# A change to a kernel

A Trainium2 kernel in raw Bass. Each change is traced through the code before it is run; then its result is given, and at the end why.

## The inputs

The reference program's inputs, by name, type and shape:

~~~text
x: float32 [8, 256, 256]
ctx_2048: float32 [8, 64, 256]
mask_Bx1xSxS2_ff0: float32 [8, 1, 256, 64]
mask_BxS2_ik0: int32 [8, 64]
L0_xattn_Wq: float32 [256, 256]
L0_xattn_bq: float32 [256]
L0_xattn_Wk: float32 [256, 64]
L0_xattn_bk: float32 [64]
L0_xattn_Wv: float32 [256, 64]
L0_xattn_bv: float32 [64]
L0_xattn_Wo: float32 [256, 256]
L0_xattn_bo: float32 [256]
L0_xattn_gamma: float32 [256]
L0_xattn_beta: float32 [256]
L1_xattn_q_w: float32 [256, 256]
L1_xattn_q_b: float32 [256]
L1_xattn_kv_w: float32 [256, 512]
L1_xattn_kv_b: float32 [512]
L1_xattn_out_w: float32 [256, 256]
L1_xattn_out_b: float32 [256]
L1_xattn_postnorm_w: float32 [256]
L1_xattn_mlp_w1: float32 [256, 1024]
L1_xattn_mlp_b1: float32 [1024]
L1_xattn_mlp_w2: float32 [1024, 256]
L1_xattn_mlp_b2: float32 [256]
L2_xattn_w_q: float32 [256, 256]
L2_xattn_w_k: float32 [256, 256]
L2_xattn_w_v: float32 [256, 256]
L2_xattn_w_o: float32 [256, 256]
L2_xattn_alpha: float32 []
L3_xattn_ln1_scale: float32 [256]
L3_xattn_ln1_offset: float32 [256]
L3_xattn_wq1: float32 [256, 2048]
L3_xattn_bq1: float32 [2048]
L3_xattn_wk1: float32 [256, 2048]
L3_xattn_bk1: float32 [2048]
L3_xattn_wv1: float32 [256, 2048]
L3_xattn_bv1: float32 [2048]
L3_xattn_wo1: float32 [2048, 256]
L3_xattn_bo1: float32 [256]
L3_xattn_bias_k1: float32 [1, 1, 16, 128]
L3_xattn_bias_v1: float32 [1, 1, 16, 128]
L3_xattn_ln2_scale: float32 [256]
L3_xattn_ln2_offset: float32 [256]
L3_xattn_wq2: float32 [256, 2048]
L3_xattn_bq2: float32 [2048]
L3_xattn_wk2: float32 [256, 2048]
L3_xattn_bk2: float32 [2048]
L3_xattn_wv2: float32 [256, 2048]
L3_xattn_bv2: float32 [2048]
L3_xattn_wo2: float32 [2048, 256]
L3_xattn_bo2: float32 [256]
L3_xattn_bias_k2: float32 [1, 1, 16, 128]
L3_xattn_bias_v2: float32 [1, 1, 16, 128]
L3_xattn_ln_mlp_scale: float32 [256]
L3_xattn_ln_mlp_offset: float32 [256]
L3_xattn_w_fc1: float32 [256, 1024]
L3_xattn_b_fc1: float32 [1024]
L3_xattn_w_fc2: float32 [1024, 256]
L3_xattn_b_fc2: float32 [256]
~~~

## The kernel

This version passes the check below. Parts that the changes do not touch are left out, as marked.

~~~python
from contextlib import ExitStack
import numpy as np
import concourse.bass as bass
from concourse import mybir
F32 = mybir.dt.float32
I32 = mybir.dt.int32
F32R = mybir.dt.float32r
BF16 = mybir.dt.bfloat16
ALU = mybir.AluOpType
ACT = mybir.ActivationFunctionType
X = mybir.AxisListType.X
PARTS = ((0, 0), (0, 1), (1, 0))
STACKED = ((0, 0), (0, 1), (1, 0), (1, 1), (0, 2), (2, 0))
STACK = len(STACKED)
STACK_DMAS = 2 * STACK
MASK_ROW = STACK * 16
MAX_ROW = MASK_ROW + 1
STACK_ROWS = MAX_ROW + 2
P = 128
D = 256
KT = D // P
B = 8
S = 256
SC = 64
QT_B = S // P
NQ = B * QT_B
T = B * S
# ... lines 28 to 32 left out
H1, D1 = 16, 16
QUADS, PIECES, UNITS = H1 // 4, 5, 2 * H1
KEYS1 = S + SC
# ... lines 36 to 38 left out
F = 1024
FT = F // P
CH = 512
NCH = T // CH
QC = CH // P
# ... lines 44 to 63 left out
class Steps:
    def __init__(self, sem, name, steps):
        self.sem, self.steps, self.per, self.k = sem(name), list(steps), len(steps), 0
        assert len(set(self.steps)) == self.per, name
    def now(self, i, step):
        return (i + 1) * self.per + (self.steps.index(step) + 1)
    def prev(self, i, step):
        return i * self.per + (self.steps.index(step) + 1)
    def end(self, iterations):
        return (iterations + 1) * self.per
    def did(self, step):
        assert self.steps[self.k % self.per] == step, (step, self.steps[self.k % self.per])
        self.k += 1
        return 1
class Tally:
    def __init__(self, sem, name, per, owned):
        self.sem, self.per, self.seed = sem(name), per, per + 1
        owned.append(self)
    def at(self, i, k=0):
        return i * self.per + (k + 1 + self.seed)
    def end(self, iterations):
        return self.at(iterations, -1)
class LaterTally(Tally):
    def __init__(self, earlier, iterations, per):
        self.sem, self.per, self.seed = earlier.sem, per, earlier.end(iterations)
# ... lines 89 to 93 left out
def build(nc, io, out):
    ctx = ExitStack()
    with ctx:
        def sem(name):
            return ctx.enter_context(nc.semaphore(name))
        def sb(name, shape, dt=F32, where=ctx):
            return where.enter_context(nc.sbuf_tensor(name, shape, dt))
# ... lines 101 to 124 left out
        early = ExitStack()
# ... lines 126 to 130 left out
        mask1 = sb("mask1", [P, B * SC], where=attn01)
# ... lines 132 to 148 left out
        y0 = sb("y0", [P, D], where=l0)
        st0 = sb("st0", [P, 6], where=l0)
        mv0 = [sb(f"mv0_{t}", [P, 4], where=l0) for t in range(2)]
        xn0 = [sb(f"xn0_{t}", [P, D], where=l0) for t in range(2)]
        xg0 = sb("xg0", [P, D], where=l0)
        l0.close()
        l1 = ExitStack()
        stack = lambda name, t, keys: sb(f"{name}1_{t}", [STACK_ROWS, H1, keys], BF16, where=l1)
        qs1, ks1 = ([stack(name, t, keys) for t in (1, 2)] for name, keys in (("qs", S), ("ks", KEYS1)))
        pT1 = [[sb(f"pT1_{t}_{r}", [P, 2 * S], where=l1) for r in range(PIECES)] for t in range(2)]
        vt1 = [sb(f"vt1_{t}", [P, 3, H1, 2 * D1], where=l1) for t in range(2)]
        oT1 = sb("oT1", [P, QUADS, S], where=l1)
        ao1 = sb("ao1", [P, QT_B, D], where=l1)
# ... lines 162 to 172 stand in the diff
        l1p = ExitStack()
        tc1 = sb("tc1", [P, KT, C], where=l1p)
        pc1 = sb("pc1", [P, 3, KT, C], BF16, where=l1p)
        l1p.close()
        mp1 = sb("mp1", [QT_B * H1, 2, P], BF16, where=l1)
        y1 = sb("y1", [P, QT_B, D], where=l1)
# ... lines 179 to 195 left out
        m1 = mlp_tiles(1, xT[:, 0, :].rearrange("p (k f) -> p k f", k=KT), xT[:, 1, :].rearrange("p (f d) -> p f d", f=FT), mlp1)
# ... lines 197 to 257 left out
        ppe = Steps(sem, "prep_pe", ["k0", "v0", "v1"])
        pdv = Steps(sem, "prep_dve", ["ones", "k0", "v0", "m1", "v1"])
# ... lines 260 to 265 left out
        E0 = tallies("l0_pe", own_pe, q=1, scores=4, turned_a=4, turned_b=4, values=4, heads=4, heads_turned=2, projected=2, normed_turned=2)
        A0 = tallies("l0_act", own_act, q_high=1, heads_out=4, weights=4, high=4, heads_turned=2, normed_turned=2)
        D0t = tallies("l0_dve", own_dve, q_low=1, masked=4, maxima=4, inverse=2, heads=2, sums=2, stats=2,
                      mean=2, eps=2, normed=2)
        G0s = tallies("l0_pool", own_pool, k_high=1, k_low=1, shifted=4, root=2, scaled=2, rows=2, bias=2)
        E1 = tallies("l1_pe", own_pe, k_ctx=1, q=1, k=1, v=1, scores=UNITS, max_turned=1, pieces=QUADS * PIECES, heads=QUADS,
                     heads_back=2, heads_turned=1, projected=1, normed_turned=1)
        A1 = tallies("l1_act", own_act, q=1, k=1, q_high=1, k_high=1, v=1, max_high=1, weights=QUADS * PIECES, heads=QUADS,
                     heads_turned=1, normed_turned=1, k_ctx=1, k_ctx_high=1)
        D1t = tallies("l1_dve", own_dve, maxima=UNITS, max_low=1, inverse=2, heads=2, sums=1, squares=2,
                      mean=1, normed=1)
        G1 = tallies("l1_pool", own_pool, k_ctx_rest=1, k_ctx_mid=1, k_ctx_low=1, rows=2, values_zero=2, values_ones=2, q_rest=1, k_rest=1, q_mid=1, k_mid=1, q_low=1, k_low=1, values=1,
                     mask=1, bias=1, root=1)
        dma_part = [sem(f"stored_parts_{t}") for t in range(2)]
        dma_part_ctx = sem("stored_parts_ctx")
        dma_stack = [sem(f"loaded_stacks_{t}") for t in range(3)]
        dma_max = sem("loaded_maxima")
        dma_rows = sem("loaded_rows")
        def mlp_counts(earlier, iterations, **names):
            return {k: LaterTally(earlier[name], 1 if name.startswith("k_ctx") else iterations, per)
                    for k, (name, per) in names.items()}
        EM = [mlp_counts(E1, B, up=("scores", FT), down=("heads", QC), turned=("heads_back", QC))]
        AM = [mlp_counts(A1, B, gelu=("weights", FT), h_high=("heads", FT), xc=("heads_turned", QC), wa_high=("q_high", 4))]
        DM = [mlp_counts(D1t, B, h_low=("maxima", FT), wa_low=("inverse", 4), wb_high=("squares", 4), x_high=("sums", 1),
                         stats=("heads", QC), mean=("mean", QC), eps=("normed", QC), normed=("max_low", QC))]
        DM[0].update(mlp_counts(G1, B, first=("k_ctx_rest", QC), rows=("k_ctx_mid", QC)))
        GM = [mlp_counts(G1, B, x_low=("q_low", 1), wb_low=("k_low", 4), root=("root", QC), xb=("bias", QC))]
        for of, steps in ((EM, dict(up=FT, down=QC, turned=QC)), (AM, dict(gelu=FT, h_high=FT, xc=QC, wa_high=4)),
                          (DM, dict(h_low=FT, wa_low=4, wb_high=4, x_high=1, stats=QC, mean=QC, eps=QC, normed=QC, first=QC, rows=QC)),
                          (GM, dict(x_low=1, wb_low=4, root=QC, xb=QC))):
# ... lines 296 to 330 left out
        def settle(eng):
            eng.nop(nofuse=True)
# ... lines 333 to 348 left out
        SLOT = ("U U k h K U U V U U Q U q U P U P U N U P U n P U P U B0 U P U B1 b0 U P P U V b1 U P U P P U P U T U t P U P P "
                "U U J h h U P U V j U U W w P U U P r m V M P P h").split()
        assert [SLOT.count(x) for x in "UPVh"] == [UNITS, QUADS * PIECES, QUADS, QUADS]
        OF_BATCH = dict(U=1, P=0, Q=3, K=3, W=1, T=-1, J=-1, N=-2, M=1, q=3, k=3, w=1, t=-1, j=-1, n=-2, m=1, r=-1,
# ... lines 353 to 362 stand in the diff
                        out.append((step, quad // QUADS, quad % QUADS))
                elif in_range(n + OF_BATCH[step]) and not (step in "QKqk" and n + OF_BATCH[step] < EARLY):
                    out.append((step, n + OF_BATCH[step], k))
            return out
# ... lines 367 to 379 left out
        def _(sp):
# ... lines 381 to 384 left out
            sp.dma_start(xT[:, :, 0:S], io["xT"][:, :, 0:S]).then_inc(dma_xT0, 16)
            sp.dma_start(w1[:, :], io["w1"]).then_inc(dma_w1, 16)
            sp.dma_start(xT[:, :, S:T], io["xT"][:, :, S:T]).then_inc(dma_xT, 16)
            sp.dma_start(xr[:, :, :], x_rows).then_inc(dma_x, 16)
            sp.dma_start(alpha[:, :], io["alpha"].partition_broadcast(P)).then_inc(dma_rowv, 16)
            sp.dma_start(row1[:, :, :], io["rows"][0:len(ROWS) - 3, :].partition_broadcast(P)).then_inc(dma_rowv, 16)
            sp.dma_start(row3[:, :, :], io["rows"][len(ROWS) - 3:, :].partition_broadcast(P)).then_inc(dma_rowv, 16)
            def wait(t, i, k=0):
                sp.wait_ge(t.sem, t.at(i, k))
                settle(sp)
            def rows1(tiles):
                for t in tiles:
                    sp.dma_start(qs1[t][MASK_ROW:MASK_ROW + 1, :, :], oz1[0:H1, 0:S]).then_inc(dma_rows, 16)
                    sp.dma_start(ks1[t][MASK_ROW:MASK_ROW + 1, :, 0:S], oz1[2 * H1:3 * H1, 0:S]).then_inc(dma_rows, 16)
                    sp.dma_start(ks1[t][MAX_ROW:MAX_ROW + 2, :, :], oz1[0:2 * H1, :]).then_inc(dma_rows, 16)
            def store1(i):
                for kind, d in (("q", q_parts), ("k", k_parts)):
                    wait(G1[f"{kind}_low"], i)
                    sp.dma_start(d[i, :, :, 0:S].rearrange("c p n -> p c n"),
                                 pt1[kind][i % 2][:, :, :, :].rearrange("p c k n -> p (c k) n")).then_inc(dma_part[i % 2], 16)
            def store_ctx1():
                wait(G1["k_ctx_low"], 0)
                for n in range(3 * KT):
                    sp.dma_start(k_parts[:, n, :, S:KEYS1].rearrange("b p n -> p b n"),
                                 pc1[:, n // KT, n % KT, :].rearrange("p (b n) -> p b n", b=B)
                                 ).then_inc(dma_part_ctx, 16)
            def load1(i):
                if i >= 3:
                    wait(E1["pieces"], i - 3, -1 + QUADS * PIECES)
# ... lines 414 to 416 left out
                for n, (a, b) in enumerate(STACKED):
                    rows = slice(n * D1, (n + 1) * D1)
                    for o, d, c in ((qs1, q_parts, a), (ks1, k_parts, b)):
                        sp.dma_start(o[i % 3][rows, :, :].rearrange("d h n -> d (h n)"),
                                     d[i, KT * c:KT * (c + 1), :, :].rearrange("k (d h) n -> (k d) (h n)", h=H1)).then_inc(dma_stack[i % 3], 16)
            def load_maxima1(i):
                wait(A1["max_high"], i)
# ... lines 424 to 429 left out
            wait(G1["rows"], 0, 1)
# ... lines 431 to 480 left out
        def _(pe):
# ... lines 482 to 502 left out
            def wait(t, i, k=0):
                pe.wait_ge(t.sem, t.at(i, k))
# ... lines 505 to 554 left out
                last.then_inc(E0["heads"].sem, 1)
            def normed_turned0(i, c):
                wait(D0t["normed"], i, c)
                if c == 0 and i + 2 < B:
                    wait(D0t["q_low"], i + 2)
                for kt in range(KT):
                    last = tr(ps[:, 7, kt * P:(kt + 1) * P], xn0[c][:, kt * P:(kt + 1) * P], ident)
                last.then_inc(E0["normed_turned"].sem, 1)
            def heads_turned0(i, c):
                wait(D0t["heads"], i, c)
                wait(A0["normed_turned"], i, c - 1)
                if i == c == 0:
                    wait(D0t["q_low"], 1)
                for kt in range(KT):
                    last = tr(ps[:, 7, kt * P:(kt + 1) * P], ao0[:, kt * P:(kt + 1) * P], ident)
                last.then_inc(E0["heads_turned"].sem, 1)
            def projected0(i, c):
                wait(A0["heads_turned"], i, c)
                for kt in range(KT):
                    last = mm(ps[:, 7, 0:D], aoT0[:, kt, :], wt(w0, W0, "wo")[:, kt, :], start=kt == 0, stop=kt == KT - 1)
                last.then_inc(E0["projected"].sem, 1)
            def project1(i, name, bank):
                for half in range(2):
                    for kt in range(KT):
                        x = xT[:, kt, i * S:(i + 1) * S]
                        lhs, rhs = ((x[:, half * P:(half + 1) * P], wt(w1, W1, "wv")[:, kt, :]) if name == "v" else
                                    (wt(w1, W1, "w" + name)[:, kt, half * P:(half + 1) * P], x))
                        last = mm(ps[:, bank, half * S:(half + 1) * S], lhs, rhs, start=kt == 0, stop=kt == KT - 1)
                last.then_inc(E1[name].sem, 1)
            def early1(i):
# ... lines 585 to 600 stand in the diff
                        wait(D0t["q_low"], 0)
                        pe.wait_ge(dma_xT, 16)
                    elif i:
                        wait(D0t["sums"], i - 2, 0)
# ... lines 605 to 609 left out
                elif step == "T":
                    if i == k == 0:
                        wait(A1["k_ctx"], 0)
                        pe.wait_ge(pdv.sem, pdv.now(0, "v0"))
                    turn0(i, k)
                elif step == "V":
# ... lines 616 to 635 stand in the diff
                    pe.wait_ge(pdv.sem, pdv.now(0, "v1"))
                h, t = u // 2, u % 2
                mm(ps[:, u % 2, 0:KEYS1], qs1[i % 3][0:MASK_ROW + 1, h, t * P:(t + 1) * P], ks1[i % 3][0:MASK_ROW + 1, h, :],
                   start=True, stop=True).then_inc(E1["scores"].sem, 1)
            def piece1(i, p):
                g, r = p // PIECES, p % PIECES
                if p == 0:
                    pe.wait_ge(dma_max, 64 * (i + 1))
                    if i == 0:
                        pe.wait_ge(pdv.sem, pdv.now(0, "v1"))
                wait(A1["weights"], i, p - 3)
# ... lines 647 to 656 left out
                last.then_inc(E1["pieces"].sem, 1)
            def values1(i, g):
                pT = pT1[(QUADS * i + g) % 2]
                wait(A1["heads"], i, g - 1)
                wait(A1["weights"], i, g * PIECES + 4)
                if g == 0:
                    wait(G1["values"], i)
                    wait(A1["v"], i)
# ... lines 665 to 669 left out
                last.then_inc(E1["heads"].sem, 1)
            def heads_back1(i, t):
                wait(A1["heads"], i, QUADS - 1)
                for g in range(QUADS):
                    last = tr(ps[:, 6 + t, g * P:(g + 1) * P], oT1[:, g, t * P:(t + 1) * P], ident)
                last.then_inc(E1["heads_back"].sem, 1)
            def turn_rows1(step, rows, bank):
# ... lines 677 to 679 left out
                last.then_inc(E1[step].sem, 1)
            def projected1(i):
                wait(A1["heads_turned"], i)
# ... lines 683 to 685 left out
                                  start=kt == 0, stop=kt == KT - 1)
                last.then_inc(E1["projected"].sem, 1)
            def maxima_turned1(i):
                wait(A1["v"], i)
# ... lines 690 to 697 stand in the diff
                        unit1(i, k)
                    elif move == "P":
                        piece1(i, k)
                    elif move == "V":
                        values1(i, k)
                    elif move == "Q":
                        if in_range(n):
                            wait(D1t["max_low"], n)
                        elif in_range(n + 2):
# ... lines 707 to 712 stand in the diff
                            wait(A1["k"], n + 2)
                        project1(i, "k", 6)
                    elif move == "N":
                        if in_range(n + 3):
                            wait(A1["q"], n + 3)
# ... lines 718 to 721 left out
                    elif move == "B0":
                        if in_range(n + 3):
                            wait(A1["k"], n + 3)
# ... lines 725 to 727 left out
                    elif move == "B1":
                        if in_range(n - 2):
                            wait(A1["normed_turned"], n - 2)
                        else:
                            wait(A1["q"], n + 3)
                        heads_back1(i, 1)
                    elif move == "T":
                        wait(D1t["heads"], i, 1)
                        turn_rows1("heads_turned", ao1, 6)
                    elif move == "W":
                        if in_range(n - 1):
                            wait(D1t["heads"], n - 1, 1)
# ... lines 740 to 746 left out
            def mlp_turn(i, t, bank=None):
                wait(DM[1]["normed"], i, t)
                wait(AM[1]["xc"], i, t - (2 if bank is None else 1))
                bank = 6 + t % 2 if bank is None else bank
                for kt in range(KT):
                    last = tr(ps[:, bank, kt * P:(kt + 1) * P], hnm[t % 2][:, kt * P:(kt + 1) * P], ident)
                last.then_inc(EM[1]["turned"].sem, 1)
# ... lines 754 to 768 left out
            def move2(move, k):
# ... lines 770 to 809 left out
                elif move == "T":
# ... lines 811 to 813 left out
                    tr(ps[0:SC, 0, 0:P], p2[k % 2][:, :], ident).then_inc(E2["weights_turned"].sem, 1)
                elif move == "O":
                    wait(A2["weights_turned"], k)
                    wait(D2["rows"], k - 1)
                    mm(ps[:, 1, 0:D], pT2[k % 2][:, :], v2[:, k // QT_B, :], start=True, stop=True).then_inc(E2["out"].sem, 1)
            def mlp_down(m, w, i, first):
                tiles = (first, first + 1)
                for t in tiles:
                    wait(DM[m]["rows"], i, t - QC)
# ... lines 823 to 837 left out
            def mlp_products(m, w):
                for i in range(NCH):
                    for f in range(FT):
                        mlp_up(m, w, i, f)
# ... lines 842 to 849 stand in the diff
            pe.wait_ge(D1t["normed"].sem, D1t["normed"].end(B))
            mlp_products(0, m1)
            for h in range(STEPS2):
                for move, k in step2(NCH, h):
# ... lines 854 to 921 left out
                def wait(t, i, k):
                    pe.wait_ge(t.sem, t.at(i, k + a * B * t.per))
# ... lines 924 to 930 left out
                    last.then_inc(E3["normed"].sem, 1)
# ... lines 932 to 1002 left out
                    pe.wait_ge(D3t["rows"].sem, attn_end(D3t["rows"], 0))
# ... lines 1004 to 1014 left out
        def _(act):
# ... lines 1016 to 1021 left out
            def wait(t, i, k=0):
                act.wait_ge(t.sem, t.at(i, k))
# ... lines 1024 to 1040 left out
            def own1(i, kind, bank):
                wait(E1[kind], i)
                if i:
                    wait(G1[f"{kind}_low"], i - 1)
                for mt in range(KT):
                    last = copy(t1[kind][:, mt, :], ps[:, bank, mt * S:(mt + 1) * S], bias=pvec(f"L1_b{kind}", mt))
                last.then_inc(A1[kind].sem, 1)
                wait(A1[kind], i)
                if i >= 2:
                    act.wait_ge(dma_part[i % 2], 32 * (i // 2))
                copy(pt1[kind][i % 2][:, 0, :, :], t1[kind][:, :, :]).then_inc(A1[f"{kind}_high"].sem, 1)
# ... lines 1052 to 1054 left out
            def turned0(i, u):
                wait(E0["values"], i, u - 2)
                for half, name in ((0, "a"), (1, "b")):
                    wait(E0[f"turned_{name}"], i, u)
                    last = copy(pT0[u % 2][:, 4 * half:4 * half + 4, :], ps[:, 4 + half, :].rearrange("p (k n) -> p k n", k=4))
                last.then_inc(A0["high"].sem, 1)
            def heads_out0(i, u):
                wait(E0["values"], i, u)
                wait(E0["heads"], i, u - 2)
                copy(oT0[u % 2][:, :], ps[:, 5, 0:2 * P]).then_inc(A0["heads_out"].sem, 1)
            def normed_columns0(i, c):
                wait(E0["normed_turned"], i, c)
# ... lines 1067 to 1069 left out
                last.then_inc(A0["normed_turned"].sem, 1)
            def heads_columns0(i, c):
                wait(E0["heads_turned"], i, c)
                wait(E0["projected"], i, c - 1)
                for kt in range(KT):
                    last = copy(aoT0[:, kt, :], ps[:, 7, kt * P:(kt + 1) * P], bias=pvec("L0_bv", kt))
                last.then_inc(A0["heads_turned"].sem, 1)
            for step, i, k in steps0("Q1 O0 C1 N-2 H-1 O1 E2 C2 E3 O2 N-1 C3 H0 E4 O3 E5 C4"):
# ... lines 1078 to 1080 left out
                        keys_ctx1()
                elif step == "C":
                    turned0(i, k)
                elif step == "E":
# ... lines 1085 to 1097 stand in the diff
                wait(E1["pieces"], i, p)
                if quad >= 2:
                    wait(E1["heads"], i, g - 2)
                exp(pT1[quad % 2][r][:, :], ps[:, 2 + (QUADS * PIECES * i + p) % 3, :], scale=SCALE1).then_inc(A1["weights"].sem, 1)
            def heads1(i, g):
                wait(E1["heads"], i, g)
                if i and g == 0:
                    wait(E1["heads_back"], i - 1, 1)
                copy(oT1[:, g, :], ps[:, 5, 0:S]).then_inc(A1["heads"].sem, 1)
            def columns1(step, i, bank, o, **scaled):
                wait(E1[step], i)
                for kt in range(KT):
                    last = copy(o(kt), ps[:, bank, kt * S:(kt + 1) * S], **{name: pvec(v, kt) for name, v in scaled.items()})
                last.then_inc(A1[step].sem, 1)
            def values1(i):
                wait(E1["v"], i)
                if i >= 2:
                    wait(E1["heads"], i - 2, QUADS - 1)
                if i == 0:
                    wait(G1["values_ones"], 0, 1)
                copy(vt1[i % 2][:, 0:2, :, 0:D1], ps[:, 7, :].rearrange("p (t h d) -> p t h d", t=QT_B, h=H1)
                     ).then_inc(A1["v"].sem, 1)
            def maxima_high1(i):
                wait(E1["max_turned"], i)
# ... lines 1122 to 1129 stand in the diff
                        weights1(i, k)
                    elif move == "h":
                        heads1(i, k)
                    elif move == "q":
                        own1(i, "q", 7)
                    elif move == "k":
                        own1(i, "k", 6)
                    elif move == "n":
                        columns1("normed_turned", i, 7, lambda kt: nT[:, kt, i * S:(i + 1) * S], scale="L1_norm")
                    elif move == "t":
                        if i:
# ... lines 1141 to 1146 stand in the diff
            def mlp_columns(i, t, bank=None):
                wait(EM[1]["turned"], i, t)
                wait(GM[1]["x_low"], i - 1)
                for kt in range(KT):
                    last = copy(xc3[:, kt, t * P:(t + 1) * P], ps[:, 6 + t % 2 if bank is None else bank, kt * P:(kt + 1) * P],
                                pvec("lnm_o", kt), pvec("lnm_s", kt))
                last.then_inc(AM[1]["xc"].sem, 1)
            def move2(move, k):
# ... lines 1155 to 1165 left out
                elif move == "w":
                    wait(E2["values_out"], 0, k)
                    copy(v2[:, 4 * k:4 * k + 4, :].rearrange("p b n -> p (b n)"), ps[0:SC, 6:8, :].rearrange("p k n -> p (k n)"),
                         scale=alpha[0:SC, :]).then_inc(A2["values_out"].sem, 1)
# ... lines 1170 to 1180 left out
                elif move == "c":
                    wait(E2["weights_turned"], k)
                    wait(E2["out"], k - 2)
                    copy(pT2[k % 2][:, :], ps[0:SC, 0, 0:P]).then_inc(A2["weights_turned"].sem, 1)
# ... lines 1185 to 1187 left out
            def mlp_gelu(m, w, loaded, func):
# ... lines 1189 to 1192 left out
                for i in range(NCH):
                    for f in range(FT):
                        wait(EM[m]["up"], i, f)
                        wait(DM[m]["h_low"], i, f - 2)
                        nc.scalar.activation(w["hf"][f % 2][:, :], ps[:, f % 2, :], func, bias=fvec(m, f)
                                             ).then_inc(AM[m]["gelu"].sem, 1)
# ... lines 1199 to 1206 stand in the diff
            act.wait_ge(E1["normed_turned"].sem, E1["normed_turned"].end(B))
            act.wait_ge(D1t["normed"].sem, D1t["normed"].end(B))
            mlp_gelu(0, m1, dma_m1, ACT.Gelu_apprx_tanh)
            for h in range(STEPS2):
                for move, k in step2(NCH, h):
# ... lines 1212 to 1257 left out
                def wait(t, i, k):
                    act.wait_ge(t.sem, t.at(i, k + a * B * t.per))
# ... lines 1260 to 1265 left out
                    last.then_inc(A3["normed"].sem, 1)
# ... lines 1267 to 1309 left out
                    act.wait_ge(D3t["rows"].sem, attn_end(D3t["rows"], 0))
# ... lines 1311 to 1318 left out
        def _(dve):
# ... lines 1320 to 1341 left out
                    last = v.tensor_scalar(vbd[:, :, hf, D0:D0 + 1], ones[:, 0:B * G0].unsqueeze(2), const("half", hf), None, ALU.mult)
                last.then_inc(pdv.sem, pdv.did("v0"))
            def mask_row0():
                v.tensor_scalar(mask1[:, :], maski[:, :], 0.0, MASKED, ALU.is_equal, ALU.mult).then_inc(pdv.sem, pdv.did("m1"))
            def values_ctx1():
                dve.wait_ge(ppe.sem, ppe.now(0, "v1"))
                for e in range(2):
                    heads = vc1[:, :, :, :].rearrange("p b (g e r) d -> p (b g) e r d", e=2, r=2)[:, :, e]
                    v.tensor_scalar(heads[:, :, :, D1:D1 + 1],
                                    const("half", e).unsqueeze(2).unsqueeze(3).broadcast_to([P, B * H1 // 4, 2, 1]),
                                    1.0, None, ALU.mult)
                    last = v.tensor_scalar(heads[:, :, :, 0:D1],
                                           ps[:, 0:4, :].rearrange("p k (g e r d) -> p (k g) e r d", e=2, r=2, d=D1)[:, :, e],
                                           const("half", e), None, ALU.mult)
                last.then_inc(pdv.sem, pdv.did("v1"))
            def wait(t, i, k=0):
                dve.wait_ge(t.sem, t.at(i, k))
            def own(t, i, k, ins):
                ins.then_inc(t.sem, 1)
                dve.wait_ge(t.sem, t.at(i, k))
            def queries0(i):
                wait(A0["q_high"], i)
# ... lines 1364 to 1366 left out
                last.then_inc(D0t["q_low"].sem, 1)
            def maxima0(i, u):
                t, hf = u // 2, u % 2
                wait(E0["scores"], i, u)
                wait(E0["turned_b"], i, u - 4)
# ... lines 1372 to 1375 left out
                v.tensor_reduce(mx0[u][:, :], p, X, ALU.max).then_inc(D0t["maxima"].sem, 1)
            def sums0(i, c):
                wait(E0["projected"], i, c)
                wait(G0s["bias"], i, c)
                own(D0t["sums"], i, c, v.tensor_tensor(y0[:, :], ps[:, 7, 0:D], xb0[c][:, :], ALU.add))
                own(D0t["stats"], i, c, v.bn_stats(st0[:, :], y0[:, :]))
                settle(dve)
                own(D0t["mean"], i, c, v.bn_aggr(mv0[c][:, 0:2], st0[:, :]))
                v.tensor_scalar(mv0[c][:, 2:3], mv0[c][:, 1:2], EPS0, None, ALU.add).then_inc(D0t["eps"].sem, 1)
            def normed0(i, c):
# ... lines 1386 to 1393 stand in the diff
                own(D0t["inverse"], i, c, v.reciprocal(ri0[:, :].unsqueeze(2), av[:, :, D0:D0 + 1]))
                wait(E0["heads_turned"], i, c - 1)
                for kt in range(KT):
                    last = v.tensor_tensor(
# ... lines 1398 to 1401 left out
                last.then_inc(D0t["heads"].sem, 1)
# ... lines 1403 to 1418 left out
            def maxima1(i, u):
                h, t = u // 2, u % 2
                wait(E1["scores"], i, u)
                if u == 0 and i >= 2:
                    wait(E1["max_turned"], i - 2)
                v.tensor_reduce(nm1[i % 2][:, t, h:h + 1], ps[:, u % 2, 0:KEYS1], X, ALU.max, negate=True
                                ).then_inc(D1t["maxima"].sem, 1)
            def heads_out1(i, t):
                wait(E1["heads_back"], i, t)
                av = ps[:, 6 + t, :].rearrange("p (h d) -> p h d", h=H1)
                own(D1t["inverse"], i, t, v.reciprocal(ri1[:, t, :].unsqueeze(2), av[:, :, D1:D1 + 1]))
                if i:
                    wait(E1["heads_turned"], i - 1)
                v.tensor_tensor(ao1[:, t, :].rearrange("p (h d) -> p h d", h=H1), av[:, :, 0:D1],
                                ri1[:, t, :].unsqueeze(2).broadcast_to([P, H1, D1]), ALU.mult).then_inc(D1t["heads"].sem, 1)
            def residual1(i):
                wait(E1["projected"], i)
                wait(G1["bias"], i)
# ... lines 1437 to 1441 left out
                v.tensor_scalar(ms1[:, 1, :], ms1[:, 0, :], 1.0 / D, EPS1, ALU.mult, ALU.add).then_inc(D1t["mean"].sem, 1)
            def normed1(i):
                wait(G1["root"], i)
                if i:
                    wait(E1["normed_turned"], i - 1)
                for t in range(QT_B):
                    last = v.tensor_scalar(n1[:, t, :], y1[:, t, :], ms1[:, 2, t:t + 1], None, ALU.mult)
                last.then_inc(D1t["normed"].sem, 1)
# ... lines 1450 to 1460 stand in the diff
                    elif move in ("b0", "b1"):
                        heads_out1(i, int(move == "b1"))
                    elif move == "j":
# ... lines 1464 to 1478 left out
                                ).then_inc(DM[1]["normed"].sem, 1)
            def mlp_input_high(m, w, i):
                if m:
                    wait(AM[1]["xc"], i, QC - 1)
# ... lines 1483 to 1500 left out
                    v.scalar_tensor_tensor(xr[:, k, :], ps[:, 1, 0:D], sm[:, 2:3], xr[:, k, :], ALU.mult, ALU.add).then_inc(D2["rows"].sem, 1)
# ... lines 1502 to 1534 left out
                        v.tensor_tensor(rows, ps[:, 2 + t, D:2 * D], rows, ALU.add).then_inc(DM[m]["rows"].sem, 1)
# ... lines 1536 to 1600 left out
            def attend(a):
                def wait(t, i, k):
                    dve.wait_ge(t.sem, t.at(i, k + a * B * t.per))
# ... lines 1604 to 1620 left out
                                    ).then_inc(D3t["normed"].sem, 1)
# ... lines 1622 to 1643 left out
                    v.tensor_tensor(rows(i, k), ps[:, 7, 0:D], xb3[k % 2][:, :], ALU.add).then_inc(D3t["rows"].sem, 1)
# ... lines 1645 to 1665 left out
                def early():
# ... lines 1667 to 1695 left out
        def _(pool):
# ... lines 1697 to 1707 left out
            def wait(t, i, k=0):
                pool.wait_ge(t.sem, t.at(i, k))
            def alone1(t, i, k, ins):
                ins.then_inc(t.sem, 1)
                wait(t, i, k)
                settle(pool)
# ... lines 1714 to 1719 left out
            def keys0(i):
# ... lines 1721 to 1724 left out
                wait(G0s["k_high"], i)
                settle(pool)
                g.tensor_tensor(kp0[1][:, :, :], k, kp0[0][:, :, :].bitcast(F32), ALU.subtract).then_inc(G0s["k_low"].sem, 1)
            def shift0(i, u):
                wait(D0t["maxima"], i, u)
                p = p0[u][:, :].rearrange("p (h k) -> p h k", k=SC)
                g.tensor_tensor(p, p, mx0[u][:, :].unsqueeze(2).broadcast_to([P, H0 // 2, SC]), ALU.subtract).then_inc(G0s["shifted"].sem, 1)
            def keys_ctx1():
                wait(A1["k_ctx_high"], 0)
                g.tensor_tensor(tc1[:, :, :], tc1[:, :, :], pc1[:, 0, :, :], ALU.subtract).then_inc(G1["k_ctx_rest"].sem, 1)
                wait(G1["k_ctx_rest"], 0)
                settle(pool)
                g.tensor_copy(pc1[:, 1, :, :], tc1[:, :, :]).then_inc(G1["k_ctx_mid"].sem, 1)
                wait(G1["k_ctx_mid"], 0)
                settle(pool)
                g.tensor_tensor(pc1[:, 2, :, :], tc1[:, :, :], pc1[:, 1, :, :], ALU.subtract).then_inc(G1["k_ctx_low"].sem, 1)
            def rows0(i, c):
                wait(D0t["normed"], i, c)
                wait(G0s["rows"], i, c - 1)
                g.tensor_tensor(xg0[:, :], xn0[c][:, :], prow("L0_gamma"), ALU.mult).then_inc(G0s["scaled"].sem, 1)
                wait(G0s["scaled"], i, c)
                settle(pool)
                g.tensor_tensor(xq(i, c), xg0[:, :], prow("L0_beta"), ALU.add).then_inc(G0s["rows"].sem, 1)
            def bias0(i, c):
                wait(D0t["sums"], i, c - 2)
                settle(pool)
                g.tensor_tensor(xb0[c][:, :], xq(i, c), prow("L0_bo"), ALU.add).then_inc(G0s["bias"].sem, 1)
# ... lines 1752 to 1757 stand in the diff
                    keys0(i)
                    if i == 0:
                        keys_ctx1()
                elif step == "M":
# ... lines 1762 to 1769 left out
                elif step == "R":
                    root0(i, k)
                    for early, at in ((0, B - 2), (1, B - 1)):
                        if i == at and k == 1:
                            settle(pool)
# ... lines 1775 to 1780 stand in the diff
                    bias0(i, k)
            def values1(i):
                if i >= 2:
                    wait(E1["heads"], i - 2, QUADS - 1)
# ... lines 1785 to 1798 stand in the diff
                g.tensor_tensor(xb1[:, :, :], xr[:, QT_B * i:QT_B * (i + 1), :], prow("L1_bo").unsqueeze(1).broadcast_to([P, QT_B, D]),
                                ALU.add).then_inc(G1["bias"].sem, 1)
            def root1(i):
                wait(D1t["mean"], i)
                g.tensor_tensor(ms1[:, 2, :], ms1[:, 1, :], const("minus_half").broadcast_to([P, QT_B]), ALU.pow
# ... lines 1804 to 1811 stand in the diff
                alone1(G1["values_zero"], 0, t, g.memset(vt1[t][:, :, :, :], 0.0))
                alone1(G1["values_ones"], 0, t, g.memset(vt1[t][:, 0:2, :, D1:D1 + 1], 1.0))
            for n in SLOTS:
                if in_range(n - 1):
# ... lines 1816 to 1828 left out
            def mlp_input_low(m, w, i):
# ... lines 1830 to 1832 left out
                g.tensor_tensor(low[:, :, :], x, high[:, :, :].bitcast(F32), ALU.subtract).then_inc(GM[m]["x_low"].sem, 1)
# ... lines 1834 to 1852 left out
            pool.wait_ge(E1["normed_turned"].sem, E1["normed_turned"].end(B))
            pool.wait_ge(D1t["normed"].sem, D1t["normed"].end(B))
            pool.wait_ge(A1["normed_turned"].sem, A1["normed_turned"].end(B))
# ... lines 1856 to 1862 left out
                def wait(t, i, k):
                    pool.wait_ge(t.sem, t.at(i, k + a * B * t.per))
# ... lines 1865 to 1910 left out
                    pool.wait_ge(DM[0]["rows"].sem, DM[0]["rows"].end(NCH))
# ... lines 1912 to 1915 left out
                    pool.wait_ge(D3t["rows"].sem, attn_end(D3t["rows"], 0))
# ... lines 1917 to 1923 left out
            pool.wait_ge(D3t["rows"].sem, attn_end(D3t["rows"], 1))
            mlp_low(1, m3, "b_fc2")
def kernel(**inputs):
# ... lines 1927 to 1936 left out
    rows = np.arange(P)
    const = np.concatenate([
        np.eye(P, dtype=f), (rows[:, None] // D0 % 4 == np.arange(4)).astype(f) * f(SCALE0),
# ... lines 1940 to 1952 left out
    def heads(n):
# ... lines 1954 to 1990 left out
~~~

## The check

Each version is built for the chip and then run in the instruction-level simulator with its race detector on. The run must end, and the outputs must be finite and agree with the reference within bounds. A version can fail by a data race, a semaphore race, a deadlock, NaN or inf, wrong values, a read of memory that it has not written, or a refusal by the build. The simulator fills memory that was never written with NaN and refuses most reads of bytes that still belong to an earlier tile. The race detector takes semaphore waits and drains, with what follows from them, as order. Queue order serves between TensorE's matmuls and transposes, except in the row-tile case below; on another engine it does not order a compute instruction's write after an earlier compute instruction's read, whatever the distance. It also counts as data races, when nothing orders them, two engines on one PSUM bank and 32-partition quadrant, reads included; two matmuls from different row tiles of one tiling mode into one bank and quadrant; and two Pool instructions in which different Q7 cores both read or both write the same 16 partitions, the cores being counted from each operand's start partition. A wait on an engine's compute instruction covers its earlier compute instructions. Most reads of SBUF or PSUM bytes last written under another tensor's name are refused, padding included.

## Change 1, to the kernel above

~~~diff
--- before.py
+++ after.py
@@ -162,11 +162,11 @@
         aoT1 = sb("aoT1", [P, KT, S], where=l1)
         xb1 = sb("xb1", [P, QT_B, D], where=l1)
         sq1 = sb("sq1", [P, D], where=l1)
-        nm1 = [sb(f"nm1_{t}", [P, QT_B, H1], where=l1) for t in range(2)]
         ri1 = sb("ri1", [P, QT_B, H1], where=l1)
         ms1 = sb("ms1", [P, 3, QT_B], where=l1)
         sb("beside_l0", [P, 32], where=l1)
         qs1, ks1 = [stack("qs", 0, S)] + qs1, [stack("ks", 0, KEYS1)] + ks1
+        nm1 = [sb(f"nm1_{t}", [P, QT_B, H1], where=l1) for t in range(2)]
         t1 = {n: sb(f"{n}1", [P, KT, S], where=l1) for n in "qk"}
         pt1 = {n: [sb(f"{n}p1_{t}", [P, 3, KT, S], BF16, where=l1) for t in range(2)] for n in "qk"}
         oz1 = sb("oz1", [3 * H1, KEYS1], BF16, where=l1)
@@ -353,10 +353,13 @@
                         B0=-1, B1=-1, b0=-1, b1=-1)
         EARLY = 2
         SLOTS = range(EARLY - 3, B + 2)
+        SLOT_FIRST = ("U U U U U U U U K U U U U U U k U Q U U U U U U q U W U U U U U w U U U U U M m").split()
+        assert SLOT_FIRST.count("U") == UNITS
         def slot(n):
             out = []
-            for at, step in enumerate(SLOT):
-                k = SLOT[:at].count(step)
+            order = SLOT_FIRST if n == SLOTS[0] else SLOT
+            for at, step in enumerate(order):
+                k = order[:at].count(step)
                 if step in "Vh":
                     quad = QUADS * n + k - 1
                     if 0 <= quad < QUADS * B:
@@ -585,16 +588,17 @@
                 wait(D0t["masked"], B - 1, 2 + i)
                 project1(i, "q", 2 * i)
                 project1(i, "k", 2 * i + 1)
-            def values_ctx1():
-                wait(A1["q"], EARLY - 1)
-                wait(A1["k"], EARLY - 1)
-                for b in range(B):
+            def values_ctx1(half):
+                wait(A1["q"], half)
+                wait(A1["k"], half)
+                for b in range(half * B // 2, (half + 1) * B // 2):
                     for hf in range(2):
                         for kt in range(KT):
                             last = mm(ps[HALF * hf:HALF * (hf + 1), b // 2, (b % 2) * D:(b % 2 + 1) * D],
                                       cT[:, kt, b * SC:(b + 1) * SC], wt(w1, W1, "wv")[:, kt, :],
                                       start=kt == 0, stop=kt == KT - 1)
-                last.then_inc(ppe.sem, ppe.did("v1"))
+                if half:
+                    last.then_inc(ppe.sem, ppe.did("v1"))
             for step, i, k in steps0("T1 N-2 S4 V1 H-1 S5 P-1 B0 B1 T2 S6 V2 N-1 T3 H0 S7 V3 P0 T4 Q2 B2 V4 B3"):
                 if step == "Q":
                     if i == 1:
@@ -616,20 +620,22 @@
                     values0(i, k)
                     if i == B - 1 and 1 <= k < 1 + EARLY:
                         early1(k - 1)
-                    elif i == B - 1 and k == 1 + EARLY:
-                        values_ctx1()
                 elif step == "B":
                     heads0(i, k)
+                    if i == B - 1 and k == 3:
+                        values_ctx1(0)
                 elif step == "H":
                     heads_turned0(i, k)
                 elif step == "P":
                     projected0(i, k)
+                    if i == B - 1 and k == 1:
+                        values_ctx1(1)
                 elif step == "N":
                     normed_turned0(i, k)
             def unit1(i, u):
                 if u == 0:
                     pe.wait_ge(dma_stack[i % 3], STACK_DMAS * 16 * (i // 3 + 1))
-                    pe.wait_ge(dma_rows, 9 * 16)
+                    pe.wait_ge(dma_rows, (9 if i else 3) * 16)
                     wait(G1["mask"], i)
                 wait(D1t["maxima"], i, u - 2)
                 if i == 0 and u < 2:
@@ -690,8 +696,6 @@
                 wait(D1t["maxima"], i, UNITS - 1)
                 tr(ps[0:QT_B * H1, 7, 0:P], nm1[i % 2][:, :, :].rearrange("p t h -> p (t h)"), ident
                    ).then_inc(E1["max_turned"].sem, 1)
-            for t in (A0["normed_turned"], D0t["normed"], D0t["heads"]):
-                pe.wait_ge(t.sem, t.end(B))
             for n in SLOTS:
                 for move, i, k in slot(n):
                     if move == "U":
@@ -707,6 +711,9 @@
                             wait(A1["q"], n + 2)
                         project1(i, "q", 7)
                     elif move == "K":
+                        if n == SLOTS[0]:
+                            for t in (A0["normed_turned"], D0t["normed"], D0t["heads"]):
+                                pe.wait_ge(t.sem, t.end(B))
                         if in_range(n - 2):
                             wait(D1t["sums"], n - 2)
                         elif in_range(n + 2):
@@ -842,8 +849,8 @@
                         if m and i == 0 and f == 1:
                             pe.wait_ge(D3t["rows"].sem, attn_end(D3t["rows"], 1))
                             pe.wait_ge(A3["copied_b"].sem, attn_end(A3["copied_b"], 1))
-                        if m and i + 1 < NCH and 2 <= f < 2 + QC:
-                            mlp_turn(i + 1, f - 2)
+                        if m and i + 1 < NCH and FT - QC <= f:
+                            mlp_turn(i + 1, f - (FT - QC))
                     for t in range(0, QC, 2):
                         mlp_down(m, w, i, t)
             pe.wait_ge(A1["normed_turned"].sem, A1["normed_turned"].end(B))
@@ -1085,13 +1092,16 @@
                     weights0(i, k)
                 elif step == "O":
                     heads_out0(i, k)
-                    if i == B - 1 and 1 <= k < 1 + EARLY:
-                        own1(k - 1, "q", 2 * k - 2)
-                        own1(k - 1, "k", 2 * k - 1)
+                    if i == B - 1 and k == 1:
+                        own1(0, "q", 0)
+                        own1(0, "k", 1)
                 elif step == "N":
                     normed_columns0(i, k)
                 elif step == "H":
                     heads_columns0(i, k)
+                    if i == B - 1 and k == 1:
+                        own1(1, "q", 2)
+                        own1(1, "k", 3)
             def weights1(i, p):
                 g, r = p // PIECES, p % PIECES
                 quad = QUADS * i + g
@@ -1122,8 +1132,6 @@
                 if i:
                     act.wait_ge(dma_max, 64 * i)
                 copy(mp1[:, 0, :], ps[0:QT_B * H1, 7, 0:P]).then_inc(A1["max_high"].sem, 1)
-            for t in (D0t["normed"], G0s["rows"], E0["normed_turned"]):
-                act.wait_ge(t.sem, t.end(B))
             for n in SLOTS:
                 for move, i, k in slot(n):
                     if move == "P":
@@ -1141,6 +1149,9 @@
                             wait(E1["projected"], i - 1)
                         columns1("heads_turned", i, 6, lambda kt: aoT1[:, kt, :], bias="L1_bv")
                     elif move == "w":
+                        if n == SLOTS[0]:
+                            for t in (D0t["normed"], G0s["rows"], E0["normed_turned"]):
+                                act.wait_ge(t.sem, t.end(B))
                         values1(i)
                     elif move == "m":
                         maxima_high1(i)
@@ -1199,8 +1210,8 @@
                         wait(EM[m]["down"], i, -1)
                         wait(AM[m]["gelu"], i, f)
                         copy(w["h"][0][:, f, :], w["hf"][f % 2][:, :]).then_inc(AM[m]["h_high"].sem, 1)
-                        if m and i + 1 < NCH and 2 <= f < 2 + QC:
-                            mlp_columns(i + 1, f - 2)
+                        if m and i + 1 < NCH and FT - QC <= f:
+                            mlp_columns(i + 1, f - (FT - QC))
                     for h in range(0 if m else STEPS2):
                         for move, k in step2(i, h):
                             move2(move, k)
@@ -1386,8 +1397,8 @@
                 wait(G0s["root"], i, c)
                 wait(E0["normed_turned"], i, c - 2)
                 wait(G0s["scaled"], i, c - 2)
-                v.tensor_scalar(xn0[c][:, :], y0[:, :], mv0[c][:, 0:1], mv0[c][:, 3:4], ALU.subtract, ALU.mult
-                                ).then_inc(D0t["normed"].sem, 1)
+                v.scalar_tensor_tensor(xn0[c][:, :], y0[:, :], mv0[c][:, 0:1], mv0[c][:, 3:4].broadcast_to([P, D]), ALU.subtract, ALU.mult
+                                       ).then_inc(D0t["normed"].sem, 1)
             def heads0(i, c):
                 wait(E0["heads"], i, 2 * c + 1)
                 av = ps[:, 6, :].rearrange("p (h d) -> p h d", d=2 * D0)
@@ -1450,11 +1461,12 @@
             def maxima_low1(i):
                 wait(A1["max_high"], i)
                 v.tensor_tensor(mp1[:, 1, :], ps[0:QT_B * H1, 7, 0:P], mp1[:, 0, :], ALU.subtract).then_inc(D1t["max_low"].sem, 1)
-            for t in (A0["normed_turned"], G0s["rows"], E0["normed_turned"]):
-                dve.wait_ge(t.sem, t.end(B))
             values_ctx1()
             dve.wait_ge(dma_rowv, 48)
             for n in SLOTS:
+                if n == SLOTS[1]:
+                    for t in (A0["normed_turned"], G0s["rows"], E0["normed_turned"]):
+                        dve.wait_ge(t.sem, t.end(B))
                 for move, i, k in slot(n):
                     if move == "U":
                         maxima1(i, k)
@@ -1752,6 +1764,14 @@
             def root0(i, c):
                 wait(D0t["eps"], i, c)
                 root(mv0[c][:, 3:4], mv0[c][:, 2:3]).then_inc(G0s["root"].sem, 1)
+            def mask_row1(i, *own_work):
+                if i >= 3:
+                    wait(E1["pieces"], i - 3, QUADS * PIECES - 1)
+                wait(*own_work)
+                settle(pool)
+                alone1(G1["mask"], i, 0, g.tensor_copy(
+                    ks1[i % 3][MASK_ROW:MASK_ROW + 1, :, S:KEYS1],
+                    mask1[MASK_ROW:MASK_ROW + 1, i * SC:(i + 1) * SC].unsqueeze(1).broadcast_to([1, H1, SC])))
             pool.wait_ge(pdv.sem, pdv.now(0, "k0"))
             for step, i, k in steps0("R-2 G-4 K1 M2 X0 G-3 M3 R-1 M4 M5 X1"):
                 if step == "K":
@@ -1775,6 +1795,9 @@
                             parts1(early, "q")
                             settle(pool)
                             parts1(early, "k")
+                            if early == 0:
+                                pool.wait_ge(pdv.sem, pdv.now(0, "m1"))
+                                mask_row1(0, G1["k_low"], 0)
                 elif step == "G":
                     rows0(i, k)
                 elif step == "X":
@@ -1785,14 +1808,6 @@
                 else:
                     pool.wait_ge(pdv.sem, pdv.now(0, "v1"))
                 g.tensor_copy(vt1[i % 2][:, 2, :, 0:D1 + 1], vc1[:, i, :, :]).then_inc(G1["values"].sem, 1)
-            def mask_row1(i, *own_work):
-                if i >= 3:
-                    wait(E1["pieces"], i - 3, QUADS * PIECES - 1)
-                wait(*own_work)
-                settle(pool)
-                alone1(G1["mask"], i, 0, g.tensor_copy(
-                    ks1[i % 3][MASK_ROW:MASK_ROW + 1, :, S:KEYS1],
-                    mask1[MASK_ROW:MASK_ROW + 1, i * SC:(i + 1) * SC].unsqueeze(1).broadcast_to([1, H1, SC])))
             def bias1(i):
                 if i:
                     wait(D1t["sums"], i - 1)
@@ -1804,8 +1819,6 @@
                                 ).then_inc(G1["root"].sem, 1)
             for t in (A0["normed_turned"], D0t["normed"], E0["normed_turned"], G0s["rows"]):
                 pool.wait_ge(t.sem, t.end(B))
-            pool.wait_ge(pdv.sem, pdv.now(0, "m1"))
-            mask_row1(0, G1["k_low"], EARLY - 1)
             for t in range(2):
                 wait(G1["k_low"], EARLY - 1)
                 settle(pool)
~~~

### Trace

1. The hunks, in order.
   - nm1 moves in l1 from before ri1 to after qs1[0] and ks1[0].
   - SLOT_FIRST is a new order for slot n = -1, with an assertion on its U count.
   - PE values_ctx1 splits into halves (banks 0-1, then 2-3) after heads0(7,3) and projected0(7,1).
   - unit1's wait on dma_rows becomes 3*16 for batch 0 and stays 9*16 otherwise.
   - PE's end-of-layer-0 waits move to the first K, ACT's to the first w, DVE's to SLOTS[1].
   - mlp_turn and mlp_columns move from f = 2..5 to f = 4..7.
   - ACT own1(1) moves from heads_out0(7,2) to heads_columns0(7,1).
   - DVE normed0 becomes scalar_tensor_tensor with a broadcast third operand.
   - Pool mask_row1(0) moves inside layer 0, after parts1(0).

2. nm1 placement. nm1[0] is now written by maxima1(0) before the layer-0 end waits, so it must not lie over l0. It stands after `sb("beside_l0", ...)`, where tensors already written early (t1, pt1) stand. Removing 2 x 128 bytes before the pad lowers qs1[0] and ks1[0] by 256 bytes. Without nm1 the sizes of l1's tensors up to and including the pad sum to 36,864 + 20,480 + 12,288 + 4,096 + 3 x 2,048 + 1,024 + 128 + 24 + 128 = 81,176. Does l0 end below that? Lines 132 to 148 hold most of l0 and are left out, so this stays open. From t1 onward the addresses do not move.

3. Does the assertion on SLOT_FIRST hold? The groups of U between the other letters are short, and UNITS = 32. Read by eye the groups come to 8, 6, 1, 6, 2, 5 and 5, one too many; a reading by eye of a run of identical letters can be off by one. An order that failed this at once would never leave the build, so the possibility is held as a small one. For n = -1, U, W and M give batch 0 and K and Q give batch 2; P, V, B and J fall outside.

4. The split values_ctx1. Half 0 covers b = 0..3, banks 0 and 1, and waits A1 q and k of batch 0. Those were read from banks 0 and 1 by own1(0, "q", 0) and own1(0, "k", 1). Half 1 covers banks 2 and 3 and waits for batch 1. DVE reads banks 0-3 after `ppe.now(0, "v1")`, which the second half alone increments, and TensorE completes in order. unit1(0, u) for u < 2 waits pdv "v1". No bank has two engines on it here.

5. Can the halves deadlock? Half 1 needs own1(1), which ACT issues after heads_columns0(7,1). That needs PE's heads_turned0(7,1), queued before projected0(7,1) and half 1. own1(1) waits G1 q_low and k_low of batch 0, produced by Pool's parts1(0) at R(6,1), from own1(0) at O(7,1). Pool's parts1(1) at R(7,1) follows root0(7,1), which follows sums0(7,1), which needs projected0(7,1), issued before half 1. The chain has no cycle.

6. Pool mask_row1(0). It waits pdv "m1" inside trip 7, ahead of bias0(7,1). If mask_row0 were queued on DVE behind sums0(7,1), this would be a cycle; the call of mask_row0 is left out. It writes ks1[0]'s mask row, columns S to KEYS1, which rows1's DMA does not write, and mask1 is under attn01. The k_low wait in it is met by parts1(0, "k") just above.

7. The moved end waits. On PE only U's precede K, on banks 0-1 and tile 0 of the stacks; K's bank 6 comes after the three waits. On ACT, own1(2) writes t1 and pt1, past l0, from PE results already behind those waits; w writes vt1 after its waits. On DVE, slot -1 writes nm1[0] and mp1. mp1 lies over l1p's closed tensors, and max_high(0) follows every unit of batch 0, hence the loaded context parts. DVE's writes over l0 start at slot 1, behind the waits.

8. normed0: (y0 - mean) * root, with the root broadcast at step 0. Both inputs start at partition 0, so the hang that the Trainium skill describes for inputs in different quadrants does not arise. The value is unchanged.

9. The MLP move. FT = 8 and QC = 4, so f = 4..7 gives t = 0..3, the same four turns in banks 6 and 7. ACT gelu(f) advances with h_low(f-2). If DVE queued mlp_input_high(i+1) before h_low(5) it would block the ACT column at f = 7; that placement is left out.

10. The dma_rows wait: `pe.wait_ge(dma_rows, (9 if i else 3) * 16)`. rows1 issues three DMAs per tile, all `.then_inc(dma_rows, 16)`, so the full count is 144 and one semaphore serves all three tiles. What makes 48 mean that tile 0's three have landed? The Trainium skill's DMA page says DMAs in flight on one semaphore can fill each other's counts, and that completion is not in issue order even for one issuing engine. So tile 1's and tile 2's rows must be issued only after the first 48 are known to have arrived.

11. Can SP's later rows be held behind PE's wait itself? In the kernel before, unit1(0) waited for 9*16, so all nine DMAs had to be issued without depending on any unit of batch 0; otherwise it would have deadlocked. SP has no hunk, so that still holds. Hence the six later increments are not ordered after PE's wait of 48. A wait on dma_rows by SP itself, between tile 0 and tiles 1 and 2, would order them. The printed rows1, store1, store_ctx1 and load1 lines have no such wait, and the old code, waiting for the total, had no use for one. The calls in lines 431 to 480 are left out.

12. A possible meeting: tile 0's third DMA lags, while a DMA of tile 1 adds its 16, or part engines of several DMAs add to 48. PE then passes with part of the rows that rows1 loads into tile 0 not landed. The wait of 48 can be met by different sets of increments, which is a semaphore race whether or not the simulated timing shows stale rows.

13. Weighing. The halves, the moved end waits and the normed0 form close. Left open by unseen lines are the l0 end, the place of mask_row0 and the MLP input step; the U count is open as a reading by eye. The strongest finding is dma_rows at 48: a partial count over DMAs that the old code shows to be issued independently of batch 0's units, with no printed wait between them. The forecast is a semaphore race on dma_rows, unless the unseen lines order the rows of tiles 1 and 2 behind the first 48.

Verdict before the run: it fails with a semaphore race (chance of passing: 40 in 100).

### Result

The version failed with a data race.

~~~text
RaceCondition: Single-core race (core 0)
WRITE(xg0) without proper synchronization with prior op WRITE(qs1_0) that updates loaded_rows to 16, but this WRITE only waited on loaded_rows >= 0. The prior op is SDMA packets on HWDGE queue of SP (qSPDynamicHW) engines 0,1,2,3,4,5,6,7,8,9,10,11,12,13,14,15 (#17 on engine 0).
Prior Instruction I-73 :  SP DMACopy out=[dt.bfloat16@qs1_0_set+393216:[[4096, 1], [256, 16], [1, 256]]] in=[dt.bfloat16@oz1_set:[[320, 16], [1, 1], [1, 256]]] queue=qSPDynamicHW mode=Copy oob_is_err=True cce_op=AluOpType.bypass single_packet=False ant_dge_precooked=False  update:S[loaded_rows]+=16
Current Instruction I-14905 :  PL TensorTensor wait:S[l0_pool_rows]>=14 out=[dt.float32@xg0_set:[[256, 128], [1, 256]]] in=[dt.float32@xn0_1_set:[[256, 128], [1, 256]], dt.float32@row1_set+256:[[1280, 128], [1, 256]]] op=AluOpType.mult  update:S[l0_pool_scaled]++1
~~~

## Trying a fix

The Pool write of `xg0` in `rows0` meets SP's earlier DMA write of `qs1_0`, partition 96, with no wait on `loaded_rows`; the two tensors therefore share bytes. `xg0` is the last printed tensor of l0. Moving `nm1` from before `ri1` to behind `ks1` took 2 x 128 bytes from under `qs1_0`, which fell by 256 bytes in l1, as step 2 counted while leaving l0's end open. A repair must restore those 256 bytes and keep early-written `nm1_0` off l0. `nm1_1` is first written in slot 0, so it may return; a wider pad replaces `nm1_0`, which goes behind `y1`, over the closed l1p, so nothing up to l1p moves from its passing place. Steps 10 to 12 also leave `dma_rows` at 48 unguarded; SP must wait before tiles 1 and 2.

~~~diff
--- before.py
+++ after.py
@@ -163,9 +163,9 @@
         xb1 = sb("xb1", [P, QT_B, D], where=l1)
         sq1 = sb("sq1", [P, D], where=l1)
+        nm1_late = sb("nm1_1", [P, QT_B, H1], where=l1)
         ri1 = sb("ri1", [P, QT_B, H1], where=l1)
         ms1 = sb("ms1", [P, 3, QT_B], where=l1)
-        sb("beside_l0", [P, 32], where=l1)
+        sb("beside_l0", [P, 64], where=l1)
         qs1, ks1 = [stack("qs", 0, S)] + qs1, [stack("ks", 0, KEYS1)] + ks1
-        nm1 = [sb(f"nm1_{t}", [P, QT_B, H1], where=l1) for t in range(2)]
         t1 = {n: sb(f"{n}1", [P, KT, S], where=l1) for n in "qk"}
         pt1 = {n: [sb(f"{n}p1_{t}", [P, 3, KT, S], BF16, where=l1) for t in range(2)] for n in "qk"}
@@ -177,4 +177,5 @@
         mp1 = sb("mp1", [QT_B * H1, 2, P], BF16, where=l1)
         y1 = sb("y1", [P, QT_B, D], where=l1)
+        nm1 = [sb("nm1_0", [P, QT_B, H1], where=l1), nm1_late]
         n1 = sb("n1", [P, QT_B, D], where=l1)
         l1.close()
@@ -398,4 +399,7 @@
             def rows1(tiles):
                 for t in tiles:
+                    if t:
+                        sp.wait_ge(dma_rows, 3 * 16)
+                        settle(sp)
                     sp.dma_start(qs1[t][MASK_ROW:MASK_ROW + 1, :, :], oz1[0:H1, 0:S]).then_inc(dma_rows, 16)
                     sp.dma_start(ks1[t][MASK_ROW:MASK_ROW + 1, :, 0:S], oz1[2 * H1:3 * H1, 0:S]).then_inc(dma_rows, 16)
~~~

128 bytes of `nm1_1` and a 256-byte pad again make 384, so `qs1_0` regains its passing offset. `nm1_0` is written after `unit1` waits for the loaded stack, likely behind the context stores, as `mp1` is. The SP wait makes 48 mean tile 0. Risks are tensors left out behind `y1`, which rise by 128 bytes, the unseen order of the `rows1` calls, and a hidden fault in the moved waits or the place of `mask_row0`. A pass is somewhat likelier than not. Chance of passing: 66 in 100.

The patched version passed the check.

The run confirms the layout and the added SP wait together, in the simulator and not on a chip. The layout cures the fault; the 128-byte rise behind `y1` fitted. "nothing up to l1p moves" is false: `ri1` and `ms1` stand 128 bytes lower. "A repair must restore those 256 bytes" is too strict: l0's end is not printed, so fewer bytes may have been enough, and an order between the `rows1` loads of tile 0 and the accesses of l0 on the shared bytes would also remove the race. "SP must wait" guesses at the left-out `rows1` calls, which may already order the tiles; one semaphore per tile would also serve. No run tested that wait alone.

## Why change 1 failed

Deciding rule, from the code's stacked allocation: two tensors may share bytes only if something orders their accesses. Before the change, both `nm1` tensors and the pad under `qs1[0]` kept the early `rows1` loads clear of l0, so no wait was needed. A chip would be harmed: the later `xg0` write replaces part of the mask row that `unit1` multiplies by. Numerical damage was not run.

The trace in hindsight. Step 2 had the lead: "lowers qs1[0] and ks1[0] by 256 bytes", then "so this stays open". Its 81,176 is right as a sum of sizes, but the l0 total was not needed to see the danger: if any of the 128 bytes of `beside_l0` were needed, less than 128 were spare, and 256 were removed. It asked only about the early write of `nm1[0]` and did not see that the `rows1` DMAs write `qs1_0` early.

Step 3's groups sum to 33; the run reached instructions, so `assert SLOT_FIRST.count("U") == UNITS` held and the reading was one too many.

Steps 10 to 12 rightly ask what makes 48 mean tile 0. No run showed a race there: the first stopped earlier, and the patched version keeps the count but has SP wait for 48 before the rows of tiles 1 and 2, so their increments come after the counted ones. Whether left-out lines already ordered them stays open. Step 13's forecast was false: it ranked the partial count above the l0 end, and the run stopped at a data race there.

To carry over. When a tensor is moved in a stacked allocation, compare the bytes taken from below each later tensor with the pad that holds it clear of a closed region, and check every early write, DMAs included, to the tensors that slid.
